# A change to a kernel

A Trainium2 kernel in raw Bass. Each change is traced through the code before it is run; then its result is given, and at the end why.

## The kernel

This version passes the check below. Parts that the changes do not touch are left out, as marked.

~~~python
import itertools
import math
from contextlib import ExitStack
import numpy as np
import concourse.bass as bass
from concourse import mybir
ALU = mybir.AluOpType
ACT = mybir.ActivationFunctionType
AX = mybir.AxisListType
F32 = mybir.dt.float32
I32 = mybir.dt.int32
U32 = mybir.dt.uint32
BF16 = mybir.dt.bfloat16
QUBITS = 6
# ... lines 15 to 80 left out
Z_BLOCK, at = {}, 0
# ... lines 82 to 87 left out
def gather_products(eng, out, tables, n, shape, names, support, base, strides, log):
    def place(index):
        return table_place([(j, names[i]) for j, i in zip(support, index)])
    for first, dims, (low, high), slope in boxes(shape, place):
        at = base + sum(i * s for i, s in zip(first, strides))
        part_out, part_tab = out.ap[0][0], tables.ap[0][0]
        run = [(strides[d] * step, count) for d, count, step in dims]
        o = bass.AP(out.tensor, out.offset + at * n, [[part_out, 128]] + [[s * n, c] for s, c in run] + [[1, n]])
        a = bass.AP(tables.tensor, tables.offset + low * n,
                    [[part_tab, 128]] + [[s[0] * n, c] for s, (_, c) in zip(slope, run)] + [[1, n]])
# ... lines 98 to 104 stand in the diff
    D = qkv_w.shape[1] // 3
    D1 = D - P
    K1 = D1 + 1
    TILES = SEQ // P
    T = TOKENS // P
    E = gate_w.shape[1]
    HID = up_w.shape[1] // E
    HC = HID // P
    SCALE = 1.0 / math.sqrt(D)
    REGION = TOKENS + P
    STEP = 4
# ... lines 116 to 119 left out
    CHUNKS = 2
    CT = T // CHUNKS
    CB = BATCHES // CHUNKS
    GATHERED_LATE = 6
    F = P // TILES
    PU = QUBITS + 1
    UNIT = 2 * QUBITS + 3
    GATE = UNIT + 1
    SHARE, DEST = UNIT + 1, UNIT + 2
    SHIFT = QUBITS + 2
# ... lines 130 to 134 left out
    with ctx:
        def sb(name, shape, dt=F32):
            return ctx.enter_context(nc.sbuf_tensor(name, shape, dt))
        def sem(name):
            return ctx.enter_context(nc.semaphore(name))
# ... lines 140 to 160 left out
        ev = sb("ev", [P, T, F])
        u = sb("u", [P, T, F])
        ident = sb("ident", [P, P])
        ones = sb("ones", [P, P])
        before_f = sb("before_f", [P, P])
        before = sb("before", [P, P], BF16)
        ones_b = sb("ones_b", [P, P], BF16)
# ... lines 168 to 171 left out
        exp_f = sb("exp_f", [P, E])
        pad_rows = sb("pad_rows", [P, REGION // P, F])
# ... lines 174 to 180 stand in the diff
        wg1 = sb("wg1", [D1, E])
        up0 = sb("up0", [P, E, HID])
# ... lines 183 to 187 left out
        lqk0 = sb("lqk0", [P, 2, P])
        lqk1 = sb("lqk1", [D1, 2, P])
# ... lines 190 to 194 left out
        mt1 = sb("mt1", [K1, P])
        spread0 = sb("spread0", [P, E, P])
# ... lines 197 to 205 stand in the diff
        angle_room = [angle_stages[:, :, :, :].rearrange("p a t f -> p (a t f)"), 0]
        def behind(room, pattern, **sizes):
            size = int(np.prod(list(sizes.values())))
# ... lines 209 to 214 stand in the diff
        var1_p = sb("var1_p", [P, CT, E])
# ... lines 216 to 227 stand in the diff
        var2_p = sb("var2_p", [P, TILES, GATE])
# ... lines 229 to 245 left out
        a2t = sb("a2t", [P, P])
        hres = sb("hres", [P, BATCHES, TILES * D])
# ... lines 248 to 257 left out
        xb = sb("xb", [P, RING, STEP, F])
        xe = sb("xe", [P, 2, STEP, E, GATE])
        xt = sb("xt", [P, STEP * P])
        hid = sb("hid", [P, STEP, HC, P])
        y = sb("y", [P, STEP, D])
        bank_a = ctx.enter_context(nc.psum_tensor("bank_a", [P, TILES, 512], F32))
        bank_b = ctx.enter_context(nc.psum_tensor("bank_b", [P, 2, 512], F32))
        bank_c = ctx.enter_context(nc.psum_tensor("bank_c", [P, 512], F32))
        bank_d = ctx.enter_context(nc.psum_tensor("bank_d", [P, 512], F32))
        ids_in = sem("ids_in")
        angles_in = [sem(f"angles_in{c}") for c in range(CHUNKS)]
        small_in = sem("small_in")
# ... lines 270 to 273 left out
        const_done = sem("const_done")
# ... lines 275 to 283 left out
        lift_copied = sem("lift_copied")
# ... lines 285 to 290 stand in the diff
        m2t_copied = sem("m2t_copied")
        gram_done = sem("gram_done")
        up_done = sem("up_done")
        up_copied = sem("up_copied")
        ev_done = sem("ev_done")
        evt_done = sem("evt_done")
        evt_copied = sem("evt_copied")
        t1_done = sem("t1_done")
        t1_read = sem("t1_read")
# ... lines 300 to 313 stand in the diff
        exp_done = sem("exp_done")
        context_done = sem("context_done")
        context_copied = sem("context_copied")
        pv_done = sem("pv_done")
        pu_done = sem("pu_done")
        at_done = sem("at_done")
        at_copied = sem("at_copied")
        t2_done = sem("t2_done")
        t2_copied = sem("t2_copied")
# ... lines 323 to 330 left out
        a2t_done = sem("a2t_done")
        a2t_copied = sem("a2t_copied")
        h2_done = sem("h2_done")
        h2_copied = sem("h2_copied")
# ... lines 335 to 354 left out
        def _(sp):
            sp.dma_start(ids[:, :, :], ids_view).then_inc(ids_in, 16)
            sp.dma_start(lift[:, :, :], emb_two).then_inc(small_in, 16)
# ... lines 358 to 364 stand in the diff
            sp.dma_start(up1[:, :, :], up_w[P:D + 1, :].rearrange("p (e h) -> p e h", e=E)).then_inc(up_in, 16)
            sp.wait_ge(pads_ready, 2)
# ... lines 367 to 369 left out
            sp.dma_start(routed[E * REGION:ROWS, :].rearrange("(p n) f -> p n f", p=P),
                         pad_rows[:, 0:2 * STEP, :]).then_inc(pads_out, 16)
# ... lines 372 to 378 stand in the diff
                sp.dma_start(xb[:, m // STEP % RING, m % STEP, :], routed[bass.ds(row, P), :]
                             ).then_inc(block_in[m // STEP % RING], 16)
            sp.sem_inc(landed, 1)
            sp.wait_ge(scattered, 16 * 2 * T)
            sp.wait_ge(table_done, 1)
            for m in range(RING * STEP):
                load_block(m)
            for m in range(BLOCKS):
                sp.wait_ge(added[m % STEP], 16 * (m // STEP) + 16)
                sp.sem_inc(landed, 1)
                if m + RING * STEP < BLOCKS:
                    load_block(m + RING * STEP)
            sp.wait_ge(h2_out, 16 * BATCHES)
        @block.gpsimd
        def _(pool):
            steps = [0]
            def step(instruction):
                steps[0] += 1
                instruction.then_inc(pool_step, 1)
            def join():
                pool.wait_ge(pool_step, steps[0])
# ... lines 400 to 432 left out
            pool.sem_inc(const_done, 1)
# ... lines 434 to 518 left out
            for m in range(BLOCKS):
# ... lines 520 to 523 left out
                pool.indirect_dma_start(
# ... lines 525 to 527 left out
                    oob_is_err=False, compute_op=ALU.add).then_inc(added[m % STEP], 16)
        @block.vector
        def _(dve):
            steps = [0]
            def step(instruction):
                steps[0] += 1
                instruction.then_inc(dve_step, 1)
            def join():
                dve.wait_ge(dve_step, steps[0])
            def quadrants(dst, src, width, done):
                for j in range(TILES):
                    r = slice(j * F, (j + 1) * F)
                    last = dve.tensor_copy(dst[r, j, :], src[r, 0:width])
                last.then_inc(done, 1)
# ... lines 542 to 556 stand in the diff
            join()
            for i in range(2):
                dve.tensor_scalar(lift[:, i, 0:D], lift[:, i, 0:D], lift_mean[:, i:i + 1], None, ALU.subtract
# ... lines 560 to 562 left out
            dve.tensor_copy(lt1[:, :, :], bank_b[0:K1, :, P:2 * P]).then_inc(lift_copied, 1)
            dve.wait_ge(lifted_done, 1)
            dve.tensor_copy(lqk0[:, :, :], bank_a[:, 0:2, 0:P])
            dve.tensor_copy(lqk1[:, :, :], bank_a[0:D1, 0:2, P:2 * P]).then_inc(lifted_copied, 1)
# ... lines 567 to 572 left out
            join()
            dve.tensor_copy(m2c[:, D:D + 1], raw[:, D:D + 1])
            dve.tensor_scalar(m2c[:, 0:D], m2[:, :], m2_mean[:, 0:1], raw[:, D + 1:D + 2], ALU.subtract, ALU.mult
# ... lines 576 to 586 stand in the diff
                return bass.AP(a.tensor, a.offset, [[a.ap[0][0], m], [P + GATE, E], [1, GATE]])
            dve.tensor_copy(mt0[:, :], bank_c[:, 0:P])
            dve.tensor_copy(mt1[:, :], bank_c[0:K1, P:2 * P])
            dve.tensor_copy(diagonal(spread0, P), bank_c[:, 0:GATE].unsqueeze(1).to_broadcast([P, E, GATE]))
            dve.tensor_copy(diagonal(spread1, K1), bank_c[0:K1, P:P + GATE].unsqueeze(1).to_broadcast([K1, E, GATE])
# ... lines 592 to 597 stand in the diff
                instruction.then_inc(circuit_step, 1)
# ... lines 599 to 666 left out
                def part(c):
                    for q in qubits:
                        k = len(Z_SUPPORT[q])
                        gather_products(dve, z_str, tables, CT, [2] * k, "ZX", Z_SUPPORT[q], Z_BLOCK[q],
                                        [2 ** i for i in range(k)], cstep)
# ... lines 672 to 691 left out
            circuit_parts = (reduce_angles, rotations, bloch_tables, z_coefficients, z_strings_low, z_strings_0,
# ... lines 693 to 695 left out
            def variance1(c):
                dve.wait_ge(t1_done, c + 1)
                dve.tensor_tensor(var1_p[:, :, :], bank_c[:, 0:CT * E].rearrange("p (t f) -> p t f", f=E),
                                  ev[:, c * CT:(c + 1) * CT, 0:E], ALU.mult).then_inc(t1_read, 1)
                dve.wait_ge(t1_read, c + 1)
                step(dve.tensor_reduce(var1_s[:, :], var1_p[:, :, :], AX.X, ALU.add))
                join()
                dve.tensor_scalar(ve1[:, :], var1_s[:, :], 1.0 / D, EPS, ALU.mult, ALU.add).then_inc(var1_done, 1)
            def features(c):
# ... lines 705 to 718 stand in the diff
                                  rinv[:, :].unsqueeze(2).to_broadcast([P, TILES, E]), ALU.mult).then_inc(pu_done, 1)
            def shares(b):
                dve.wait_ge(gap_exp, b + 1)
                step(dve.tensor_scalar(gap_1[:, :], gap_e[:, :], 1.0, None, ALU.add))
                join()
                step(dve.reciprocal(rows[:, b, 0, :, SHARE], gap_1[:, :]))
                join()
                step(dve.tensor_tensor(rows[:, b, 1, :, SHARE], rows[:, b, 0, :, SHARE], gap_e[:, :], ALU.mult))
                join()
                step(dve.tensor_tensor(shared[:, :, :, :], mask[:, b % 2],
                                       rows[:, b, :, :, SHARE:SHARE + 1].to_broadcast([P, 2, TILES, E]), ALU.mult))
                join()
                dve.tensor_tensor(ev[:, b * TILES:(b + 1) * TILES, GATE:GATE + E], shared[:, 0], shared[:, 1], ALU.add
# ... lines 732 to 738 stand in the diff
                step(dve.tensor_reduce(slot_r[:, :, :], slot_e[:, :, :, :], AX.X, ALU.add))
                join()
                dve.scalar_tensor_tensor(slot[:, b], choice[:, b % 2], float(REGION), slot_r[:, :, :],
# ... lines 742 to 748 stand in the diff
                                       ALU.mult))
                join()
                step(dve.tensor_reduce(var2_s[:, :], var2_p[:, :, :], AX.X, ALU.add))
                join()
                dve.tensor_scalar(ve2[:, :], var2_s[:, :], 1.0 / D, EPS, ALU.mult, ALU.add).then_inc(var2_done, 1)
            def route(b):
# ... lines 755 to 772 left out
            def normed(b):
                dve.wait_ge(rs2_done, b + 1)
                dve.tensor_tensor(gap_2[:, :], gap[:, :], rs2[:, :], ALU.mult).then_inc(gap_done, 1)
                step(dve.tensor_tensor(
                    rows[:, b, :, :, 0:UNIT], ev[:, b * TILES:(b + 1) * TILES, 0:UNIT].unsqueeze(1).to_broadcast(
                        [P, 2, TILES, UNIT]),
                    rs2[:, :].unsqueeze(1).unsqueeze(3).to_broadcast([P, 2, TILES, UNIT]), ALU.mult))
# ... lines 780 to 809 stand in the diff
            step(dve.tensor_scalar(nblk_i[:, :], count_i[:, :], 7, None, ALU.arith_shift_right))
            join()
# ... lines 812 to 862 left out
        def _(act):
            def trig(c):
                act.wait_ge(circuit_step, c * CIRCUIT_STEPS + REDUCED)
                act.activation(sine[:, :, :], turned.rearrange("p t f -> p f t"), ACT.Sin).then_inc(trig_done, 1)
                act.wait_ge(circuit_step, c * CIRCUIT_STEPS + REDUCED + 1)
                act.activation(cosine[:, :, :], folded.rearrange("p t f -> p f t"), ACT.Sin,
                               bias=half_pi[:, 0:1], scale=-1.0).then_inc(trig_done, 1)
            def up_copy():
                act.wait_ge(up_done, 1)
                act.copy(up_all[:, :], bank_a[:, 0, 0:HID]).then_inc(up_copied, 1)
# ... lines 873 to 896 stand in the diff
                    act.wait_ge(context_done, b)
# ... lines 898 to 907 stand in the diff
                    act.wait_ge(gates_done, b)
                act.activation(gap_e[:, :], gap_2[:, :], ACT.Exp).then_inc(gap_exp, 1)
            act.wait_ge(dve_step, 1)
# ... lines 911 to 944 stand in the diff
                act.wait_ge(hid_done, s + 1)
                if m >= STEP:
                    act.wait_ge(y_mm, m - STEP + 1)
                act.activation(hid[:, n, :, :], bank_a[:, 0:HC, n * P:(n + 1) * P], ACT.Gelu).then_inc(gelu_done, 1)
            def xt_copy(s):
# ... lines 950 to 952 left out
                act.copy(xt[:, :], bank_d[:, :]).then_inc(xt_copied, 1)
# ... lines 954 to 962 left out
        def _(pe):
            pe.wait_ge(ident_done, 1)
            pe.wait_ge(centered, 2)
            for i in range(2):
                pe.transpose(bank_b[:, i, 0:P], lift[:, i, 0:P], ident[:, :])
                mm = pe.transpose(bank_b[0:K1, i, P:2 * P], lift[:, i, P:D + 1], ident[:, :])
            mm.then_inc(lift_done, 1)
# ... lines 970 to 975 left out
            pe.matmul(bank_a[:, 2, 0:D], lt0[:, 1, :], wqkv0[:, 2 * D:3 * D], start=True, stop=False)
            pe.matmul(bank_a[:, 2, 0:D], lt1[:, 1, :], wqkv1[:, 2 * D:3 * D], start=False, stop=True)
            pe.matmul(bank_a[:, 3, 0:E], lt0[:, 0, :], lt0[:, 0, 0:E], start=True, stop=False)
# ... lines 979 to 988 stand in the diff
            pe.wait_ge(m2t_copied, 1)
            pe.matmul(bank_d[:, 0:GATE], mt0[:, :], mt0[:, 0:GATE], start=True, stop=False)
# ... lines 991 to 996 stand in the diff
                mm = pe.matmul(bank_a[:, 0, 0:HID], spread1[:, e, :], up1[:, e, :], start=False, stop=(e == E - 1))
            mm.then_inc(up_done, 1)
            def flat(tensor, b):
# ... lines 1000 to 1110 stand in the diff
            def a2_transpose(b):
# ... lines 1112 to 1166 stand in the diff
                pe.wait_ge(xe_done, s + 1)
                if s > 0:
                    pe.wait_ge(xt_copied, s)
                for n in range(STEP):
                    mm = pe.transpose(bank_d[:, n * P:(n + 1) * P],
                                      xe[:, s % 2, n, :, :].rearrange("p e f -> p (e f)"), ident[:, :])
                mm.then_inc(xt_done, 1)
            def up_proj(s):
# ... lines 1175 to 1177 left out
                for c in range(HC):
                    mm = pe.matmul(bank_a[:, c, :], up_all[:, c * P:(c + 1) * P], xt[:, :], start=True, stop=True)
                mm.then_inc(hid_done, 1)
            def down_proj(m):
# ... lines 1182 to 1185 left out
                for c in range(HC):
                    mm = pe.matmul(bank_b[:, m % 2, 0:D], hid[:, m % STEP, c, :], down[:, bass.ds(first + c * D, D)],
                                   start=(c == 0), stop=(c == HC - 1))
                mm.then_inc(y_mm, 1)
# ... lines 1190 to 1202 left out
def kernel(x, L0_tok_quantum_params, L0_tok_post_w, L0_tok_post_b, L0_attn_W_qkv, L0_attn_b_qkv, L0_ffn_Wg,
# ... lines 1204 to 1210 left out
    tiles = x.shape[1] // 128
    wide = 128 // tiles
    unit = 2 * QUBITS + 3
    emb_two = np.zeros((tiles, wide, 2, embed + 1), np.float32)
# ... lines 1215 to 1218 left out
    emb_raw = np.zeros((tiles, wide, embed + 2), np.float32)
    emb_raw[:, 0:QUBITS, 0:embed] = np.asarray(L0_tok_post_w).T
    emb_raw[:, QUBITS, 0:embed] = L0_tok_post_b
# ... lines 1222 to 1235 stand in the diff
            embed + 1, experts * hidden),
        "down_w": np.asarray(L0_ffn_W2).reshape(experts, hidden // 128, 128, embed).transpose(2, 0, 1, 3).reshape(
# ... lines 1238 to 1249 left out
~~~

## The check

Each version is built for the chip and then run in the instruction-level simulator with its race detector on. The run must end, and the outputs must be finite and agree with the reference within bounds. A version can fail by a data race, a semaphore race, a deadlock, NaN or inf, wrong values, a read of memory that it has not written, or a refusal by the build. The simulator fills memory that was never written with NaN and refuses most reads of bytes that still belong to an earlier tile. The race detector takes semaphore waits and drains, with what follows from them, as order. Queue order serves between TensorE's matmuls and transposes, except in the row-tile case below; on another engine it does not order a compute instruction's write after an earlier compute instruction's read, whatever the distance. It also counts as data races, when nothing orders them, two engines on one PSUM bank and 32-partition quadrant, reads included; two matmuls from different row tiles of one tiling mode into one bank and quadrant; and two Pool instructions in which different Q7 cores both read or both write the same 16 partitions, the cores being counted from each operand's start partition. A wait on an engine's compute instruction covers its earlier compute instructions. Most reads of SBUF or PSUM bytes last written under another tensor's name are refused, padding included.

## Change 1, to the kernel above

~~~diff
--- before.py
+++ after.py
@@ -98,7 +98,7 @@
         b = bass.AP(tables.tensor, tables.offset + (128 + high) * n,
                     [[part_tab, 128]] + [[s[1] * n, c] for s, (_, c) in zip(slope, run)] + [[1, n]])
         log(eng.tensor_tensor(o, a, b, ALU.mult))
-def build(nc, token_ids, angles, emb_two, emb_raw, one_at, qkv_w, gate_w, up_w, down_w, out):
+def build(nc, token_ids, angles, emb_two, emb_raw, qkv_w, gate_w, up_w, down_w, out):
     P = 128
     TOKENS = token_ids.shape[0] * token_ids.shape[1]
     BATCHES, SEQ = token_ids.shape
@@ -174,7 +174,6 @@
         gelu_ahead = sb("gelu_ahead", [P, 1])
         lift = sb("lift", [P, 2, D + 1])
         raw = sb("raw", [P, D + 2])
-        one_sb = sb("one_sb", [P, P])
         wqkv0 = sb("wqkv0", [P, 3 * D])
         wqkv1 = sb("wqkv1", [K1, 3 * D])
         wg0 = sb("wg0", [P, E])
@@ -197,9 +196,8 @@
         spread1 = sb("spread1", [K1, E, P])
         var1_w = sb("var1_w", [P, TILES, E])
         var2_w = sb("var2_w", [P, TILES, GATE + E])
-        key_w = sb("key_w", [P, P])
-        query_w = sb("query_w", [P, P])
-        merge_w = sb("merge_w", [P, F])
+        score_d = sb("score_d", [F, E, E])
+        score_w = sb("score_w", [P, E, E])
         h2_w = sb("h2_w", [P, TILES, D])
         up_all = sb("up_all", [P, HID])
         string_room = [string_stages[:, :, :].rearrange("p k t -> p (k t)"), 0]
@@ -209,6 +207,10 @@
             room[1] += size
             return room[0][:, room[1] - size:room[1]].rearrange(pattern, **sizes)
         down = behind(string_room, "p (k d) -> p (k d)", k=E * HC, d=D)
+        up_room = [up0[:, :, :].rearrange("p e h -> p (e h)"), 0]
+        u_rep = behind(up_room, "p (r j g f) -> p r j g f", r=2, j=TILES, g=TILES, f=F)
+        w_rep = behind(up_room, "p (r j g f) -> p r j g f", r=2, j=TILES, g=TILES, f=F)
+        w_part = behind(up_room, "p (t a b) -> p t a b", t=CT, a=E, b=E)
         ge = behind(angle_room, "p (e m) -> p e m", e=E, m=BLOCKS)
         ge_w = behind(angle_room, "p (e m) -> p e m", e=E - 1, m=BLOCKS)
         ev_t = sb("ev_t", [P, CB * P])
@@ -216,12 +218,13 @@
         var1_s = sb("var1_s", [P, CT])
         ve1 = sb("ve1", [P, CT])
         rs1 = sb("rs1", [P, CT])
-        ut = sb("ut", [P, 2, P])
-        keys_t = sb("keys_t", [P, SEQ])
-        u2t = sb("u2t", [P, P])
+        w = sb("w", [P, T, F])
+        nmax = sb("nmax", [P, 2, TILES])
+        wt = sb("wt", [P, 2, P])
+        keys_t = sb("keys_t", [P, 2, SEQ])
         queries_t = sb("queries_t", [P, SEQ])
         prob = sb("prob", [P, TILES, SEQ])
-        context_t = sb("context_t", [P, SEQ])
+        context_t = sb("context_t", [P, P])
         rinv = sb("rinv", [P, TILES])
         at = sb("at", [P, P])
         t2 = sb("t2", [P, TILES, GATE + E])
@@ -285,6 +288,8 @@
         lifted_done = sem("lifted_done")
         lifted_copied = sem("lifted_copied")
         score_done = sem("score_done")
+        score_spread = sem("score_spread")
+        score_rep = sem("score_rep")
         weights_done = sem("weights_done")
         m2_centered = sem("m2_centered")
         m2t_done = sem("m2t_done")
@@ -300,14 +305,16 @@
         var1_done = sem("var1_done")
         rs1_done = sem("rs1_done")
         u_done = sem("u_done")
-        ut_done = sem("ut_done")
-        ut_copied = sem("ut_copied")
+        reps_clear = sem("reps_clear")
+        u_rep_done = sem("u_rep_done")
+        w_done = sem("w_done")
         keys_done = sem("keys_done")
         keys_copied = sem("keys_copied")
+        wt_done = sem("wt_done")
+        wt_copied = sem("wt_copied")
         s_done = sem("s_done")
         max_done = sem("max_done")
-        u2t_done = sem("u2t_done")
-        u2t_copied = sem("u2t_copied")
+        w_rep_done = sem("w_rep_done")
         queries_done = sem("queries_done")
         queries_copied = sem("queries_copied")
         st_done = sem("st_done")
@@ -358,7 +365,6 @@
             sp.dma_start(wqkv0[:, :], qkv_w[0:P, :]).then_inc(small_in, 16)
             sp.dma_start(wqkv1[:, :], qkv_w[P:D + 1, :]).then_inc(small_in, 16)
             sp.dma_start(raw[:, :], emb_raw).then_inc(small_in, 16)
-            sp.dma_start(one_sb[:, :], one_at).then_inc(small_in, 16)
             sp.dma_start(wg0[:, :], gate_w[0:P, :]).then_inc(small_in, 16)
             sp.dma_start(wg1[:, :], gate_w[P:D, :]).then_inc(small_in, 16)
             sp.dma_start(up0[:, :, :], up_w[0:P, :].rearrange("p (e h) -> p e h", e=E)).then_inc(up_in, 16)
@@ -372,7 +378,7 @@
             sp.wait_ge(ev_done, CHUNKS)
             sp.dma_start(down[:, :], down_w).then_inc(down_in, 16)
             for b in range(BATCHES):
-                sp.wait_ge(h2_copied, b + 1)
+                sp.wait_ge(h2_copied, 2 * b + 2)
                 sp.dma_start(out_view[b], hres[:, b, :]).then_inc(h2_out, 16)
             def load_block(m):
                 row = sp.value_load(t_i[0:1, 0, m:m + 1], min_val=0, max_val=ROWS - P)
@@ -542,15 +548,17 @@
             step(dve.memset(half_pi[:, :], math.pi / 2))
             step(dve.memset(ev[:, :, :], 0.0))
             step(dve.memset(u[:, :, :], 0.0))
+            step(dve.memset(w[:, :, :], 0.0))
+            step(dve.memset(score_d[:, :, :], 0.0))
             step(dve.memset(bloch[:, :, 0, :], 1.0))
             for weights in (var1_w, var2_w, h2_w, spread0, spread1):
                 step(dve.memset(weights[:, :, :], 0.0))
             join()
             step(dve.memset(ev[:, :, QUBITS:QUBITS + 1], 1.0))
             step(dve.memset(ev[:, :, UNIT:UNIT + 1], 1.0))
-            step(dve.memset(u[:, :, PU:PU + 1], 1.0))
+            step(dve.memset(u[:, :, PU:SHIFT + 1], 1.0))
             dve.wait_ge(ident_done, 1)
-            dve.wait_ge(small_in, 16 * 7)
+            dve.wait_ge(small_in, 16 * 6)
             step(dve.tensor_reduce(lift_sum[:, :], lift[:, :, 0:D], AX.X, ALU.add))
             join()
             step(dve.tensor_scalar(lift_mean[:, :], lift_sum[:, :], 1.0 / D, None, ALU.mult))
@@ -576,11 +584,8 @@
                               ).then_inc(m2_centered, 1)
             quadrants(h2_w, m2, D, weights_done)
             dve.wait_ge(score_done, 1)
-            dve.scalar_tensor_tensor(query_w[:, :], bank_b[:, 0, 0:P], SCALE, one_sb[:, :], ALU.mult, ALU.add
-                                     ).then_inc(weights_done, 1)
-            dve.tensor_scalar(key_w[:, :], bank_b[:, 1, 0:P], SCALE, None, ALU.mult).then_inc(weights_done, 1)
-            dve.tensor_reduce(merge_w[:, :], ident[:, :].rearrange("p (j f) -> p f j", f=F), AX.X, ALU.add
-                              ).then_inc(weights_done, 1)
+            dve.tensor_tensor(score_d[0:E, :, :], bank_b[0:E, 0, 0:E].unsqueeze(2).to_broadcast([E, E, E]),
+                              ident[0:E, 0:E].unsqueeze(1).to_broadcast([E, E, E]), ALU.mult).then_inc(score_spread, 1)
             dve.wait_ge(m2t_done, 1)
             def diagonal(tensor, m):
                 a = tensor[:, :, :]
@@ -592,6 +597,13 @@
                             ).then_inc(m2t_copied, 1)
             dve.wait_ge(gram_done, 1)
             quadrants(var2_w, bank_d, GATE + E, weights_done)
+            dve.wait_ge(score_rep, 1)
+            dve.tensor_scalar(score_w[:, :, :], bank_b[:, 1, 0:E * E].rearrange("p (a b) -> p a b", a=E), SCALE, None,
+                              ALU.mult).then_inc(weights_done, 1)
+            dve.wait_ge(up_done, 1)
+            step(dve.memset(u_rep, 0.0))
+            step(dve.memset(w_rep, 0.0))
+            join()
             csteps = [0]
             def cstep(instruction):
                 csteps[0] += 1
@@ -705,14 +717,35 @@
                 dve.wait_ge(rs1_done, c + 1)
                 dve.tensor_tensor(u[:, c * CT:(c + 1) * CT, 0:PU], ev[:, c * CT:(c + 1) * CT, 0:PU],
                                   rs1[:, :].unsqueeze(2).to_broadcast([P, CT, PU]), ALU.mult).then_inc(u_done, 1)
-            def row_max(b):
-                for h in range(2):
-                    dve.wait_ge(s_done, 2 * b + h + 1)
-                    dve.tensor_reduce(u[:, b * TILES + 2 * h:b * TILES + 2 * h + 2, SHIFT],
-                                      bank_a[:, 2 * h:2 * h + 2, :], AX.X, ALU.max, negate=True).then_inc(max_done, 1)
+            def products(c):
+                dve.wait_ge(u_done, c + 1)
+                tiles = slice(c * CT, (c + 1) * CT)
+                step(dve.tensor_tensor(w_part, u[:, tiles, 0:E].unsqueeze(2).to_broadcast([P, CT, E, E]),
+                                       score_w[:, :, :].unsqueeze(1).to_broadcast([P, CT, E, E]), ALU.mult))
+                join()
+                dve.tensor_reduce(w[:, tiles, 0:E], w_part, AX.X, ALU.add).then_inc(w_done, 1)
+            def spread_u(b):
+                if b >= 2:
+                    dve.wait_ge(keys_done, b - 1)
+                dve.tensor_copy(u_rep[:, b % 2, :, :, 0:SHIFT + 1],
+                                u[:, b * TILES:(b + 1) * TILES, 0:SHIFT + 1].unsqueeze(2).to_broadcast(
+                                    [P, TILES, TILES, SHIFT + 1])).then_inc(u_rep_done, 1)
+            def row_max(b, h):
+                dve.wait_ge(s_done, 2 * b + h + 1)
+                dve.tensor_reduce(nmax[:, b % 2, 2 * h:2 * h + 2], bank_a[:, 0:2, :], AX.X, ALU.max, negate=True
+                                  ).then_inc(max_done, 1)
+            def spread_w(b):
+                dve.wait_ge(w_done, b // CB + 1)
+                if b >= 2:
+                    dve.wait_ge(queries_done, b - 1)
+                dve.tensor_copy(w_rep[:, b % 2, :, :, 0:E],
+                                w[:, b * TILES:(b + 1) * TILES, 0:E].unsqueeze(2).to_broadcast([P, TILES, TILES, E]))
+                dve.wait_ge(max_done, 2 * b + 2)
+                dve.tensor_copy(w_rep[:, b % 2, :, :, SHIFT],
+                                nmax[:, b % 2, :].unsqueeze(2).to_broadcast([P, TILES, TILES])).then_inc(w_rep_done, 1)
             def context(b):
                 dve.wait_ge(pv_done, b + 1)
-                pu = bank_c[:, 0:TILES * E].rearrange("p (j f) -> p j f", f=E)
+                pu = bank_c[:, 0:P].rearrange("p (j f) -> p j f", f=F)[:, :, 0:E]
                 step(dve.reciprocal(rinv[:, :], pu[:, :, PU]))
                 join()
                 dve.tensor_tensor(ev[:, b * TILES:(b + 1) * TILES, PU:UNIT], pu,
@@ -732,7 +765,7 @@
                                   ).then_inc(gates_done, 1)
             def slots(b):
                 dve.wait_ge(rank_done, b + 1)
-                rank = bank_a[:, 1, P:P + TILES * E].rearrange("p (j e) -> p j e", e=E)
+                rank = bank_c[:, P:P + TILES * E].rearrange("p (j e) -> p j e", e=E)
                 dve.tensor_tensor(slot_e[:, :, :, :], mask[:, b % 2],
                                   rank.unsqueeze(1).to_broadcast([P, 2, TILES, E]), ALU.mult).then_inc(rank_read, 1)
                 dve.wait_ge(rank_read, b + 1)
@@ -742,7 +775,7 @@
                                          ALU.mult, ALU.add).then_inc(slot_done, 1)
             def variance2(b):
                 dve.wait_ge(t2_done, b + 1)
-                dve.tensor_copy(t2[:, :, :], bank_a[:, 1, 0:TILES * (GATE + E)].rearrange("p (j f) -> p j f", j=TILES)
+                dve.tensor_copy(t2[:, :, :], bank_c[:, 2 * P:2 * P + TILES * (GATE + E)].rearrange("p (j f) -> p j f", j=TILES)
                                 ).then_inc(t2_copied, 1)
                 dve.wait_ge(t2_copied, b + 1)
                 step(dve.tensor_tensor(var2_p[:, :, :], t2[:, :, 0:GATE], ev[:, b * TILES:(b + 1) * TILES, 0:GATE],
@@ -780,30 +813,39 @@
             dve.wait_ge(const_done, 1)
             variance1(0)
             features(0)
-            row_max(0)
-            for part in circuit_parts[0:3]:
-                part(1)
-            for i in range(BATCHES + 2):
+            products(0)
+            for i in range(-2, BATCHES + 2):
+                if i + 2 < BATCHES and i != 2:
+                    spread_u(i + 2)
+                if 1 <= i <= BATCHES:
+                    context(i - 1)
+                if i >= 2:
+                    shares(i - 2)
+                    slots(i - 2)
+                if 0 <= i + 1 < BATCHES:
+                    row_max(i + 1, 1)
+                    spread_w(i + 1)
+                if 1 <= i <= BATCHES:
+                    variance2(i - 1)
+                if i == 2:
+                    variance1(1)
+                    features(1)
+                    products(1)
+                    spread_u(4)
+                if 1 <= i <= BATCHES:
+                    route(i - 1)
+                    normed(i - 1)
+                if i + 2 < BATCHES:
+                    row_max(i + 2, 0)
+                if i == -1:
+                    for part in circuit_parts[0:3]:
+                        part(1)
                 if i == 0:
                     for part in circuit_parts[3:6]:
                         part(1)
                 if i == 1:
                     for part in circuit_parts[6:]:
                         part(1)
-                if 1 <= i <= BATCHES:
-                    context(i - 1)
-                if i >= 2:
-                    shares(i - 2)
-                    slots(i - 2)
-                if i == 2:
-                    variance1(1)
-                    features(1)
-                if 1 <= i <= BATCHES:
-                    variance2(i - 1)
-                    route(i - 1)
-                    normed(i - 1)
-                if i + 1 < BATCHES:
-                    row_max(i + 1)
             dve.wait_ge(count_done, 1)
             step(dve.tensor_scalar(count_i[:, :], bank_a[:, 0, 0:E], float(P - 1), None, ALU.add))
             join()
@@ -873,24 +915,21 @@
             def evt_copy(c):
                 act.wait_ge(evt_done, c + 1)
                 act.copy(ev_t[:, :], bank_d[:, :]).then_inc(evt_copied, 1)
-            def ut_copy(b):
-                act.wait_ge(ut_done, b + 1)
-                act.copy(ut[:, b % 2, :], bank_d[:, 0:P]).then_inc(ut_copied, 1)
             def keys_copy(b):
                 act.wait_ge(keys_done, b + 1)
-                act.copy(keys_t[:, :].rearrange("p (j t) -> p j t", j=TILES), bank_a[:, :, 0:P]).then_inc(keys_copied, 1)
-            def u2t_copy(b):
-                act.wait_ge(u2t_done, b + 1)
-                act.copy(u2t[:, :], bank_d[:, 0:P]).then_inc(u2t_copied, 1)
+                act.copy(keys_t[:, b % 2, :], bank_d[:, :]).then_inc(keys_copied, 1)
+            def wt_copy(b):
+                act.wait_ge(wt_done, b + 1)
+                act.copy(wt[:, b % 2, :], bank_a[:, 3, 0:P]).then_inc(wt_copied, 1)
             def queries_copy(b):
                 act.wait_ge(queries_done, b + 1)
-                act.copy(queries_t[:, :].rearrange("p (j t) -> p j t", j=TILES), bank_a[:, :, 0:P]).then_inc(queries_copied, 1)
+                act.copy(queries_t[:, :], bank_d[:, :]).then_inc(queries_copied, 1)
             def at_copy(b):
                 act.wait_ge(at_done, b + 1)
-                act.copy(at[:, :], bank_d[:, 0:P]).then_inc(at_copied, 1)
+                act.copy(at[:, :], bank_a[:, 3, 0:P]).then_inc(at_copied, 1)
             def a2t_copy(b):
                 act.wait_ge(a2t_done, b + 1)
-                act.copy(a2t[:, :], bank_d[:, 0:P]).then_inc(a2t_copied, 1)
+                act.copy(a2t[:, :], bank_a[:, 3, 0:P]).then_inc(a2t_copied, 1)
             def softmax(b, h):
                 act.wait_ge(st_done, 2 * b + h + 1)
                 if b > 0:
@@ -898,10 +937,10 @@
                 act.activation(prob[:, 2 * h:2 * h + 2, :], bank_b[:, :, :], ACT.Exp).then_inc(exp_done, 1)
             def context_copy(b):
                 act.wait_ge(context_done, b + 1)
-                act.copy(context_t[:, :], bank_c[:, :]).then_inc(context_copied, 1)
-            def h2_copy(b):
-                act.wait_ge(h2_done, b + 1)
-                act.copy(hres[:, b, :].rearrange("p (h f) -> p h f", h=2), bank_a[:, 2:4, 0:2 * D]).then_inc(h2_copied, 1)
+                act.copy(context_t[:, :], bank_d[:, 0:P]).then_inc(context_copied, 1)
+            def h2_copy(b, h):
+                act.wait_ge(h2_done, 2 * b + h + 1)
+                act.copy(hres[:, b, 2 * h * D:2 * (h + 1) * D], bank_a[:, 2, 0:2 * D]).then_inc(h2_copied, 1)
             def gap_exponent(b):
                 act.wait_ge(gap_done, b + 1)
                 if b > 0:
@@ -911,34 +950,33 @@
             trig(0)
             up_copy()
             evt_copy(0)
-            ut_copy(0)
-            keys_copy(0)
-            ut_copy(1)
-            trig(1)
-            for i in range(BATCHES + 2):
-                if i < BATCHES:
-                    u2t_copy(i)
+            for i in range(-2, BATCHES + 2):
+                if 0 <= i < BATCHES:
                     queries_copy(i)
+                if i + 2 < BATCHES and i != 2:
+                    wt_copy(i + 2)
+                if 0 <= i < BATCHES:
+                    softmax(i, 0)
                 if 1 <= i <= BATCHES:
                     at_copy(i - 1)
                 if i >= 2:
                     a2t_copy(i - 2)
+                    h2_copy(i - 2, 0)
                 if i == 2:
                     evt_copy(1)
-                if i < BATCHES:
-                    softmax(i, 0)
+                    wt_copy(4)
+                if i + 2 < BATCHES:
+                    keys_copy(i + 2)
+                if i == -1:
+                    trig(1)
+                if 0 <= i < BATCHES:
+                    softmax(i, 1)
                 if i >= 2:
-                    h2_copy(i - 2)
-                if i < BATCHES:
-                    softmax(i, 1)
-                if i + 1 < BATCHES:
-                    keys_copy(i + 1)
+                    h2_copy(i - 2, 1)
                 if 1 <= i <= BATCHES:
                     gap_exponent(i - 1)
-                if i < BATCHES:
+                if 0 <= i < BATCHES:
                     context_copy(i)
-                if i + 2 < BATCHES:
-                    ut_copy(i + 2)
             act.activation(gelu_ahead[:, :], half_pi[:, 0:1], ACT.Gelu)
             def gelu(m):
                 s, n = divmod(m, STEP)
@@ -979,10 +1017,8 @@
             pe.matmul(bank_a[:, 3, 0:E], lt1[0:D1, 0, :], lt1[0:D1, 0, 0:E], start=False, stop=True
                       ).then_inc(lifted_done, 1)
             pe.wait_ge(lifted_copied, 1)
-            for i in range(2):
-                pe.matmul(bank_b[:, i, 0:P], lqk0[:, i, :], lqk0[:, 1 - i, :], start=True, stop=False)
-                mm = pe.matmul(bank_b[:, i, 0:P], lqk1[:, i, :], lqk1[:, 1 - i, :], start=False, stop=True)
-            mm.then_inc(score_done, 1)
+            pe.matmul(bank_b[:, 0, 0:P], lqk0[:, 0, :], lqk0[:, 1, :], start=True, stop=False)
+            pe.matmul(bank_b[:, 0, 0:P], lqk1[:, 0, :], lqk1[:, 1, :], start=False, stop=True).then_inc(score_done, 1)
             pe.wait_ge(m2_centered, 1)
             pe.transpose(bank_c[:, 0:P], m2c[:, 0:P], ident[:, :])
             pe.transpose(bank_c[0:K1, P:2 * P], m2c[:, P:D + 1], ident[:, :]).then_inc(m2t_done, 1)
@@ -991,6 +1027,10 @@
             pe.matmul(bank_d[:, 0:GATE], mt1[0:D1, :], mt1[0:D1, 0:GATE], start=False, stop=True)
             pe.matmul(bank_d[:, GATE:GATE + E], mt0[:, :], wg0[:, :], start=True, stop=False)
             pe.matmul(bank_d[:, GATE:GATE + E], mt1[0:D1, :], wg1[:, :], start=False, stop=True).then_inc(gram_done, 1)
+            pe.wait_ge(score_spread, 1)
+            pe.wait_ge(const_done, 1)
+            pe.matmul(bank_b[:, 1, 0:E * E], ones[0:F, :], score_d[:, :, :].rearrange("p a b -> p (a b)"),
+                      start=True, stop=True).then_inc(score_rep, 1)
             pe.wait_ge(up_in, 32)
             for e in range(E):
                 pe.matmul(bank_a[:, 0, 0:HID], spread0[:, e, :], up0[:, e, :], start=(e == 0), stop=False)
@@ -1000,111 +1040,118 @@
                 return tensor[:, b * TILES:(b + 1) * TILES, :].rearrange("p j f -> p (j f)")
             def ev_transpose(c):
                 pe.wait_ge(ev_done, c + 1)
+                if c == 1:
+                    pe.wait_ge(queries_copied, 3)
                 for k in range(CB):
                     mm = pe.transpose(bank_d[:, k * P:(k + 1) * P], flat(ev, c * CB + k), ident[:, :])
                 mm.then_inc(evt_done, 1)
             def ev_gram(c):
                 pe.wait_ge(evt_copied, c + 1)
+                if c == 1:
+                    pe.wait_ge(t2_copied, 2)
                 for k in range(CB):
                     mm = pe.matmul(bank_c[:, k * TILES * E:(k + 1) * TILES * E], ev_t[:, k * P:(k + 1) * P],
                                    var1_w[:, :, :].rearrange("p j f -> p (j f)"), start=True, stop=True)
                 mm.then_inc(t1_done, 1)
-            def u_transpose(b):
-                pe.wait_ge(u_done, b // CB + 1)
+            def keys(b):
+                pe.wait_ge(u_rep_done, b + 1)
                 if b == 0:
                     pe.wait_ge(evt_copied, 1)
                 if b == 1:
-                    pe.wait_ge(ut_copied, 1)
-                if b == 2:
-                    pe.wait_ge(u2t_copied, 1)
+                    pe.wait_ge(keys_copied, 1)
+                if b >= 2:
+                    pe.wait_ge(queries_copied, b - 1)
+                if b == 4:
+                    pe.wait_ge(evt_copied, 2)
+                for j in range(TILES):
+                    mm = pe.transpose(bank_d[:, j * P:(j + 1) * P],
+                                      u_rep[:, b % 2, j, :, :].rearrange("p g f -> p (g f)"), ident[:, :])
+                mm.then_inc(keys_done, 1)
+            def factor(b):
+                pe.wait_ge(w_done, b // CB + 1)
+                if b > 0:
+                    pe.wait_ge(wt_copied, b)
                 if b == 3:
                     pe.wait_ge(at_copied, 1)
+                if b == 4:
+                    pe.wait_ge(at_copied, 2)
                 if b >= 4:
-                    pe.wait_ge(a2t_copied, b - 3)
-                if b == 4:
-                    pe.wait_ge(evt_copied, 2)
-                pe.transpose(bank_d[:, 0:P], flat(u, b), ident[:, :]).then_inc(ut_done, 1)
-            def keys(b):
-                pe.wait_ge(ut_copied, b + 1)
+                    pe.wait_ge(a2t_copied, b - 4 if b > 4 else 1)
+                pe.transpose(bank_a[:, 3, 0:P], flat(w, b), ident[:, :]).then_inc(wt_done, 1)
+            def queries(b):
+                pe.wait_ge(w_rep_done, b + 1)
                 if b == 0:
-                    pe.wait_ge(up_copied, 1)
+                    pe.wait_ge(keys_copied, 2)
                 if b > 0:
-                    pe.wait_ge(queries_copied, b)
-                if b >= 2:
-                    pe.wait_ge(t2_copied, b - 1)
-                if b >= 3:
-                    pe.wait_ge(h2_copied, b - 2)
+                    pe.wait_ge(context_copied, b)
                 for j in range(TILES):
-                    r = slice(j * F, (j + 1) * F)
-                    mm = pe.matmul(bank_a[:, j, 0:P], key_w[r, :], ut[r, b % 2, :], start=True, stop=True)
-                mm.then_inc(keys_done, 1)
-            def scores(b):
-                pe.wait_ge(keys_copied, b + 1)
-                for j in range(TILES):
-                    r = slice(j * F, (j + 1) * F)
-                    mm = pe.matmul(bank_a[:, j, :], ut[r, b % 2, :], keys_t[r, :], start=True, stop=True)
-                    if j % 2:
-                        mm.then_inc(s_done, 1)
-            def u2_transpose(b):
-                pe.wait_ge(max_done, 2 * b + 2)
-                pe.wait_ge(ut_copied, min(b + 2, BATCHES))
-                if b >= 3:
-                    pe.wait_ge(a2t_copied, b - 2)
-                pe.transpose(bank_d[:, 0:P], flat(u, b), ident[:, :]).then_inc(u2t_done, 1)
-            def queries(b):
-                pe.wait_ge(u2t_copied, b + 1)
-                for j in range(TILES):
-                    r = slice(j * F, (j + 1) * F)
-                    mm = pe.matmul(bank_a[:, j, 0:P], query_w[r, :], u2t[r, :], start=True, stop=True)
+                    mm = pe.transpose(bank_d[:, j * P:(j + 1) * P],
+                                      w_rep[:, b % 2, j, :, :].rearrange("p g f -> p (g f)"), ident[:, :])
                 mm.then_inc(queries_done, 1)
-            def scores_t(b, h):
-                if h == 0:
-                    pe.wait_ge(queries_copied, b + 1)
-                    if b > 0:
-                        pe.wait_ge(exp_done, 2 * b)
-                else:
-                    pe.wait_ge(exp_done, 2 * b + 1)
-                for k in range(2):
-                    r = slice((2 * h + k) * F, (2 * h + k + 1) * F)
-                    mm = pe.matmul(bank_b[:, k, :], u2t[r, :], queries_t[r, :], start=True, stop=True)
-                mm.then_inc(st_done, 1)
+            def both_scores(bt, bs, h):
+                if 0 <= bt < BATCHES:
+                    pe.wait_ge(queries_copied, bt + 1)
+                    if 2 * bt + h > 0:
+                        pe.wait_ge(exp_done, 2 * bt + h)
+                if 0 <= bs < BATCHES:
+                    pe.wait_ge(keys_copied, bs + 1)
+                    pe.wait_ge(wt_copied, bs + 1)
+                    if 2 * bs + 1 - h > 0:
+                        pe.wait_ge(max_done, 2 * bs + 1 - h)
+                for n in range(2):
+                    if 0 <= bt < BATCHES:
+                        k = 2 * h + n
+                        r = slice(k * F, (k + 1) * F)
+                        mm = pe.matmul(bank_b[:, n, :], keys_t[r, bt % 2, k * P:(k + 1) * P], queries_t[r, :],
+                                       start=True, stop=True)
+                        if n == 1:
+                            mm.then_inc(st_done, 1)
+                    if 0 <= bs < BATCHES:
+                        j = 2 * (1 - h) + n
+                        r = slice(j * F, (j + 1) * F)
+                        mm = pe.matmul(bank_a[:, n, :], wt[r, bs % 2, :], keys_t[r, bs % 2, :], start=True, stop=True)
+                        if n == 1:
+                            mm.then_inc(s_done, 1)
             def context(b):
                 pe.wait_ge(exp_done, 2 * b + 2)
-                if b > 0:
-                    pe.wait_ge(pu_done, b)
+                if b + 2 < BATCHES:
+                    pe.wait_ge(keys_copied, b + 3)
                 for k in range(TILES):
-                    mm = pe.matmul(bank_c[k * F:(k + 1) * F, :], u[:, b * TILES + k, :], prob[:, k, :], start=True, stop=True)
+                    for j in range(TILES):
+                        mm = pe.matmul(bank_d[j * F:(j + 1) * F, 0:P], u[:, b * TILES + k, :], prob[:, k, j * P:(j + 1) * P],
+                                       start=(k == 0), stop=(k == TILES - 1), skip_group_check=True)
                 mm.then_inc(context_done, 1)
             def merged(b):
                 pe.wait_ge(context_copied, b + 1)
-                for j in range(TILES):
-                    mm = pe.matmul(bank_c[:, j * E:(j + 1) * E], context_t[:, j * P:(j + 1) * P], merge_w[:, 0:E],
-                                   start=True, stop=True)
-                mm.then_inc(pv_done, 1)
+                if b > 0:
+                    pe.wait_ge(t2_copied, b)
+                if b == 2:
+                    pe.wait_ge(t1_read, 2)
+                pe.transpose(bank_c[:, 0:P], context_t[:, :], ident[:, :]).then_inc(pv_done, 1)
             def a_transpose(b):
                 pe.wait_ge(pu_done, b + 1)
-                pe.wait_ge(u2t_copied, min(b + 2, BATCHES))
-                if b + 1 >= BATCHES:
+                pe.wait_ge(wt_copied, min(b + 4, BATCHES) if b != 1 else 4)
+                if b >= 2:
                     pe.wait_ge(a2t_copied, b - 1)
-                pe.transpose(bank_d[:, 0:P], flat(ev, b), ident[:, :]).then_inc(at_done, 1)
+                pe.transpose(bank_a[:, 3, 0:P], flat(ev, b), ident[:, :]).then_inc(at_done, 1)
             def gram(b):
                 pe.wait_ge(at_copied, b + 1)
                 if b > 0:
                     pe.wait_ge(rank_read, b)
-                pe.matmul(bank_a[:, 1, 0:TILES * (GATE + E)], at[:, :], var2_w[:, :, :].rearrange("p j f -> p (j f)"),
-                          start=True, stop=True).then_inc(t2_done, 1)
+                pe.matmul(bank_c[:, 2 * P:2 * P + TILES * (GATE + E)], at[:, :],
+                          var2_w[:, :, :].rearrange("p j f -> p (j f)"), start=True, stop=True).then_inc(t2_done, 1)
             def ranks(b):
                 pe.wait_ge(mask_done, b + 1)
                 pe.wait_ge(t2_copied, b + 1)
-                pe.wait_ge(queries_copied, min(b + 3, BATCHES))
+                pe.wait_ge(pu_done, min(b + 2, BATCHES))
                 at_col = P
-                pe.matmul(bank_a[:, 1, at_col:at_col + TILES * E], before[:, :],
+                pe.matmul(bank_c[:, at_col:at_col + TILES * E], before[:, :],
                           both[:, b, 0:TILES, :].rearrange("p j e -> p (j e)"), start=True, stop=False, skip_group_check=True)
-                pe.matmul(bank_a[:, 1, at_col:at_col + TILES * E], ones_b[:, :],
+                pe.matmul(bank_c[:, at_col:at_col + TILES * E], ones_b[:, :],
                           both[:, b, TILES:TILES + 1, :].to_broadcast([P, TILES, E]), start=False, stop=False,
                           skip_group_check=True)
                 for j in range(1, TILES):
-                    mm = pe.matmul(bank_a[:, 1, at_col + j * E:at_col + TILES * E], ones_b[:, :],
+                    mm = pe.matmul(bank_c[:, at_col + j * E:at_col + TILES * E], ones_b[:, :],
                                    both[:, b, 0:TILES - j, :].rearrange("p j e -> p (j e)"), start=False,
                                    stop=(j == TILES - 1), skip_group_check=True)
                 mm.then_inc(rank_done, 1)
@@ -1112,55 +1159,43 @@
                 pe.wait_ge(gates_done, b + 1)
                 pe.wait_ge(at_copied, min(b + 2, BATCHES))
                 pe.transpose(bank_d[:, 0:P], flat(ev, b), ident[:, :]).then_inc(a2t_done, 1)
-            def residual(b):
+            def residual(b, h):
                 pe.wait_ge(a2t_copied, b + 1)
-                if b > 0:
-                    pe.wait_ge(h2_copied, b)
-                for j in range(TILES):
-                    mm = pe.matmul(bank_a[:, 2 + j // 2, j % 2 * D:(j % 2 + 1) * D], a2t[:, :], h2_w[:, j, :],
-                                   start=True, stop=True)
+                if 2 * b + h > 0:
+                    pe.wait_ge(h2_copied, 2 * b + h)
+                for n in range(2):
+                    mm = pe.matmul(bank_a[:, 2, n * D:(n + 1) * D], a2t[:, :], h2_w[:, 2 * h + n, :], start=True, stop=True)
                 mm.then_inc(h2_done, 1)
-            pe.wait_ge(weights_done, 6)
+            pe.wait_ge(weights_done, 4)
             ev_transpose(0)
             ev_gram(0)
-            u_transpose(0)
-            keys(0)
-            scores(0)
-            u_transpose(1)
-            for i in range(BATCHES + 2):
-                if i < BATCHES:
-                    u2_transpose(i)
+            for i in range(-2, BATCHES + 2):
+                if 0 <= i < BATCHES:
                     queries(i)
+                if 1 <= i <= BATCHES:
+                    merged(i - 1)
+                if i + 2 < BATCHES and i != 2:
+                    factor(i + 2)
+                both_scores(i, i + 1, 0)
                 if 1 <= i <= BATCHES:
                     a_transpose(i - 1)
                 if i >= 2:
+                    ranks(i - 2)
                     a2_transpose(i - 2)
-                if i == 2:
-                    pe.wait_ge(a2t_copied, 1)
-                    ev_transpose(1)
-                    pe.wait_ge(pu_done, 2)
-                    ev_gram(1)
-                if i < BATCHES:
-                    scores_t(i, 0)
-                if i >= 2:
-                    ranks(i - 2)
+                    residual(i - 2, 0)
                 if 1 <= i <= BATCHES:
                     gram(i - 1)
+                if i == 2:
+                    ev_transpose(1)
+                    ev_gram(1)
+                    factor(4)
+                if i + 2 < BATCHES:
+                    keys(i + 2)
+                both_scores(i, i + 2, 1)
                 if i >= 2:
-                    residual(i - 2)
-                if i < BATCHES:
-                    scores_t(i, 1)
-                if i + 1 < BATCHES:
-                    keys(i + 1)
-                    scores(i + 1)
-                if i == 2:
-                    pe.wait_ge(t1_read, 2)
-                if i < BATCHES:
+                    residual(i - 2, 1)
+                if 0 <= i < BATCHES:
                     context(i)
-                if i + 2 < BATCHES:
-                    u_transpose(i + 2)
-                if i < BATCHES:
-                    merged(i)
             pe.matmul(bank_a[:, 0, 0:E], ones_b[:, :], both[:, BATCHES, TILES, :], start=True, stop=True
                       ).then_inc(count_done, 1)
             def block_transposes(s):
@@ -1222,14 +1257,11 @@
     emb_raw[:, unit, embed] = 1.0
     emb_raw[:, 0:unit, embed + 1] = 1.0
     emb_raw[:, unit + 1:unit + 1 + experts, 0:embed] = L0_ffn_b2
-    one_at = np.zeros((tiles, wide, tiles, wide), np.float32)
-    one_at[:, QUBITS + 2, :, QUBITS + 1] = 1.0
     arrays = {
         "token_ids": x,
         "angles": np.ascontiguousarray(L0_tok_quantum_params).reshape(vocab, ANGLES),
         "emb_two": emb_two.reshape(128, 2, embed + 1),
         "emb_raw": emb_raw.reshape(128, embed + 2),
-        "one_at": one_at.reshape(128, 128),
         "qkv_w": np.concatenate([L0_attn_W_qkv, np.asarray(L0_attn_b_qkv)[None]], 0),
         "gate_w": np.ascontiguousarray(L0_ffn_Wg),
         "up_w": np.concatenate([L0_ffn_W1, np.asarray(L0_ffn_b1)[:, None]], 1).transpose(1, 0, 2).reshape(
~~~

### Trace

1. Hunks in order.
   - `one_at`/`one_sb` are removed, and the `small_in` wait drops from 7 to 6.
   - `key_w`, `query_w`, `merge_w` give way to `score_d`, `score_w`. New views `u_rep`, `w_rep`, `w_part` lie over `up0`.
   - New buffers are `w`, `nmax [P,2,TILES]` and `wt [P,2,P]`; `keys_t` becomes `[P,2,SEQ]`; `context_t` shrinks to `[P,P]`.
   - Semaphores: `ut_*` and `u2t_*` go; `score_spread`, `score_rep`, `reps_clear`, `u_rep_done`, `w_done`, `w_rep_done`, `wt_*` come.
   - `h2_copied` now counts two per batch.
   - DVE setup adds memsets, the diagonal `score_d`, and memsets over `up0` after `up_done`. DVE body adds `products`, `spread_u`, `spread_w`, half-wise `row_max`, and moves ranks and t2 to bank_c.
   - ACT: keys and queries come from bank_d; `wt`, `at` and `a2t` from `bank_a[:, 3, 0:P]`; `h2_copy` is per half.
   - PE: one score matmul, `score_rep`, `factor`, transposes for keys and queries, `both_scores`, column-tiled `context`, a transposing `merged`, `residual` per half. All three loops start at -2.

2. Setup counts. The DMAs left on `small_in` are lift, wqkv0, wqkv1, raw, wg0 and wg1: 6 × 16 matches `16 * 6`. `weights_done` was 6; three increments leave (query_w, key_w, merge_w) and score_w adds one, giving 4 as in `pe.wait_ge(weights_done, 4)`. Closed.

3. Is the new score weight the right way round? Before, a query u and a key v gave sum u[k] M[k,m] v[m], with M in `bank_b[:, 0]`. Now score_d[p,a,b] = M[p,a]·δ(p,b). The ones matmul sums p, so score_w[a,b] = SCALE·M[b,a], and w[a] = sum over b of u[b]·M[b,a]. Scores are w·u over keys, which is the same form. `ones[0:F]` is guarded by `const_done`. Rows 8 to 31 of `score_d` are zeroed by the memset. Closed.

4. Can the memset of `u_rep` overtake readers of `up0`? `dve.wait_ge(up_done, 1)` follows the last up matmul, and a wait on an engine's compute instruction covers its earlier compute instructions. The later `join()` also covers `score_w`. `w_part` in `products(1)` follows the `w_done` wait inside `spread_w`. Three views need 2048 + CT·64 elements; HID is not printed, so no sum is formed.

5. `context`: `bank_d[j*F:(j+1)*F, 0:P]` accumulates over k with `start=(k == 0)`. The Trainium skill's PSUM page says a first matmul clears the bits of its bank in the quadrants it writes; each j owns one quadrant, so the interleaved groups do not disturb each other. Closed.

6. First trips of the loops.
   - PE i=-2: `factor(0)`, `keys(0)`, first-half scores of batch 0, s_done 1.
   - PE i=-1: `factor(1)`; second half after max_done 1, s_done 2; `keys(1)`; first half of batch 1 after max_done 2, s_done 3.
   - DVE: `row_max(0,0)`, `row_max(0,1)`, `spread_w(0)`, `row_max(1,0)`, in the same order.
   - ACT: `wt_copy(0)`, `keys_copy(0)`, `wt_copy(1)`, `keys_copy(1)`, `trig(1)`.
   - No cycle. The up result in bank_a bank 0 is protected, since `up_copy()` precedes `evt_copy(0)` on ACT and `keys(0)` waits `evt_copied`.

7. Do two slots of `keys_t` suffice? At i=0 ACT runs `softmax(0, 0)`, `keys_copy(2)`, `softmax(0, 1)`. `keys_copy(2)` writes `keys_t[:, 0, :]`. PE then runs `both_scores(0, 2, 1)`, which first does `pe.wait_ge(keys_copied, 3)`, then reads `keys_t[r, bt % 2, k * P:(k + 1) * P]` with bt=0, k=2 and 3. Slot 0 now holds batch 2. So key tiles 2 and 3 of batch 0 are scored with batch 2's keys, while the shift and `u` belong to batch 0.

8. Is that also a race? `keys_copy(2)` waits keys_done 3, and PE issues `keys(2)` after all earlier reads of slot 0; PE then waits for the copy. Every access is ordered, so the result is finite but stale-by-design. The same happens for each i from 0 to BATCHES-3. How far small scores move the output is unclear from this alone.

9. `a2_transpose` against its copy. The diff leaves `pe.transpose(bank_d[:, 0:P], flat(ev, b), ident[:, :]).then_inc(a2t_done, 1)` as a context line, while `a2t_copy` became `act.copy(a2t[:, :], bank_a[:, 3, 0:P])`. What lies in `bank_a[:, 3, 0:P]` then? At i=2 PE does `factor(4)` only later; its last write there is `a_transpose(1)`. So `a2t` for batch 0 gets `ev` of batch 1, taken before batch 1's gates. `residual(0, h)` multiplies this by `h2_w`, and `h2_copy` sends it to `hres[:, 0]`, from which SP's DMA sends it to `out_view[0]`. Every batch up to BATCHES-2 gets its neighbour's features. The last batch, at i=BATCHES+1, gets its own batch but the transpose made before `shares` wrote the gate columns.

10. Does step 9 raise a race or NaN sooner? The bank_a bank 3 read follows `a2t_done`, after `a_transpose(1)`, and `at_copy(1)` is earlier on ACT. The next writer, `factor(4)`, waits `a2t_copied` 1; later `factor(b)` waits b-4. The bank_d write at i follows `queries_copied` i+1, waited in `both_scores(i, i + 1, 0)`; at i=BATCHES it follows `context_copied`, waited by `merged`. Bytes read were written by PE, so no NaN.

11. Remaining banks. bank_c: `merged(b)` waits `t2_copied` b, `ranks` waits pu_done b+2, `gram` waits rank_read b, `ev_gram(1)` waits t2_copied 2, `merged(2)` waits t1_read 2. bank_a banks 0 and 1 and bank_b wait `max_done` and `exp_done`, which also order the changing row tiles. `nmax` slot reuse: `row_max(b,0)` waits s_done of b, issued after `queries(b-2)` waited `w_rep_done`. `residual` waits h2_copied 2b+h, and SP waits 2b+2.

12. Middle trip i=2 for a hang: `ranks(0)` needs pu_done 2 from `context(1)`; `a2_transpose(0)` needs gates_done 1 from `shares(0)` and at_copied 2; `slots(0)` needs rank_done 1; `variance2(1)` needs `gram(1)`; then `variance1(1)`, `products(1)` and `factor(4)` follow `ev_gram(1)`. Each has its producer earlier in its queue.

13. Weighing. Two faults are certain on every schedule: `a2t` copied from a bank that its transpose did not write, and the second half of the transposed scores reading replaced keys. Both are ordered and finite. The first alone puts another batch's features into most output rows, far beyond a bound, so the run should end and the comparison should fail.

Verdict before the run: it gives wrong values (chance of passing: 3 in 100).

### Result

The version deadlocked.

~~~text
DeadlockException: Deadlock detected!
simulate(): machine quiescent with 12 timeline(s) still parked — deadlock:
  Core 0: ACT waits for PE, PE waits for ACT.
  Core 0: ACT is stuck at I-3979 (TensorCopy, kernel.py:923): wt_done (Sem144) is 3 and must be >= 4. PE I-4576 (Matmult, kernel.py:1080) would add 1, but PE is stuck at it; 4 more instructions would add to it.
  Core 0: PE is stuck at I-4576 (Matmult, kernel.py:1080): at_copied (Sem158) is 0 and must be >= 1. ACT I-3984 (TensorCopy, kernel.py:929) would add 1, but comes 3 instructions after I-3979, where ACT is stuck; 7 more instructions would add to it.
  Core 0: PL is stuck at I-1497 (TensorTensor, kernel.py:498): var2_done (Sem161) is 0 and must be >= 1. DVE I-3149 (TensorScalarPtr, kernel.py:786) would add 1, but comes 7 instructions after I-3136, where DVE is stuck; 7 more instructions would add to it.
  Core 0: SP is st
~~~

## Trying a fix

The message has ACT at `wt_copy(3)`, needing `wt_done` 4 and holding 3, and PE at its producer, the transpose of `factor(3)`, needing `at_copied` 1 and holding 0. PE runs `factor(3)` in trip i=1 before `a_transpose(0)`, so the `if b == 3:` wait is circular; ACT also has `at_copy(0)` three instructions later. The PL line is a consequence, and the SP line is cut. The previous writer of `bank_a[:, 3, 0:P]` is `factor(2)`, which `wt_copied` 3 already covers, so the wait only has to go. `factor(4)` does come after `a_transpose(1)` and keeps its waits. Steps 7 and 9 found two further faults: `a2_transpose` must write the bank that `a2t_copy` reads, and three batches of keys must live at once. The third slot can lie over `spread0`, dead after `up_done`.

~~~diff
--- before.py
+++ after.py
@@ -223,4 +223,5 @@
         wt = sb("wt", [P, 2, P])
         keys_t = sb("keys_t", [P, 2, SEQ])
+        keys_ring = [keys_t[:, 0, :], keys_t[:, 1, :], spread0[:, 0:TILES, :].rearrange("p e f -> p (e f)")]
         queries_t = sb("queries_t", [P, SEQ])
         prob = sb("prob", [P, TILES, SEQ])
@@ -918,5 +919,5 @@
             def keys_copy(b):
                 act.wait_ge(keys_done, b + 1)
-                act.copy(keys_t[:, b % 2, :], bank_d[:, :]).then_inc(keys_copied, 1)
+                act.copy(keys_ring[b % 3], bank_d[:, :]).then_inc(keys_copied, 1)
             def wt_copy(b):
                 act.wait_ge(wt_done, b + 1)
@@ -1072,6 +1073,4 @@
                 if b > 0:
                     pe.wait_ge(wt_copied, b)
-                if b == 3:
-                    pe.wait_ge(at_copied, 1)
                 if b == 4:
                     pe.wait_ge(at_copied, 2)
@@ -1103,5 +1102,5 @@
                         k = 2 * h + n
                         r = slice(k * F, (k + 1) * F)
-                        mm = pe.matmul(bank_b[:, n, :], keys_t[r, bt % 2, k * P:(k + 1) * P], queries_t[r, :],
+                        mm = pe.matmul(bank_b[:, n, :], keys_ring[bt % 3][r, k * P:(k + 1) * P], queries_t[r, :],
                                        start=True, stop=True)
                         if n == 1:
@@ -1110,5 +1109,5 @@
                         j = 2 * (1 - h) + n
                         r = slice(j * F, (j + 1) * F)
-                        mm = pe.matmul(bank_a[:, n, :], wt[r, bs % 2, :], keys_t[r, bs % 2, :], start=True, stop=True)
+                        mm = pe.matmul(bank_a[:, n, :], wt[r, bs % 2, :], keys_ring[bs % 3][r, :], start=True, stop=True)
                         if n == 1:
                             mm.then_inc(s_done, 1)
@@ -1159,5 +1158,5 @@
                 pe.wait_ge(gates_done, b + 1)
                 pe.wait_ge(at_copied, min(b + 2, BATCHES))
-                pe.transpose(bank_d[:, 0:P], flat(ev, b), ident[:, :]).then_inc(a2t_done, 1)
+                pe.transpose(bank_a[:, 3, 0:P], flat(ev, b), ident[:, :]).then_inc(a2t_done, 1)
             def residual(b, h):
                 pe.wait_ge(a2t_copied, b + 1)
~~~

In trip 1 `factor(3)` needs only counts that earlier trips supply. `a2_transpose` already waits for `at_copied`, and the `a2t_copied` waits of `factor` and `a_transpose` guard its new bank. `keys_copy(i + 2)` now replaces batch i-1, whose last read precedes `keys(i + 2)` on PE. No space is added. The risks are that a left-out line still uses `spread0`, and that a race in trips beyond the deadlock was hidden. The printed waits show none, so a pass is likelier than not. Chance of passing: 80 in 100.

The patched version passed the check.

The run confirms that the deadlock is gone and that the outputs agree; the patched version was not run on a chip. The patch cures the fault by dropping a circular wait, and gives up no overlap or part of the change. The `a2_transpose` and `keys_ring` hunks mend faults read from the code, but no run tested either alone. A third slot in `keys_t` itself would also serve, if SBUF has room, which the printed lines do not settle.

## Why change 1 failed

The rule that decides the case comes from the code and the message: each engine takes its waits in its own queue order, so a wait whose producer stands later on the same queue, directly or through another engine, can never be met. Before the change, `u_transpose(3)` carried the same wait safely, because it was issued late in its trip, after `a_transpose(0)`.

On a chip (not run) the same semaphores would hang; the Trainium skill's page on debugging hangs names unsatisfiable waits as a usual cause.

The trace in hindsight. Step 12 went wrong. It hand-ran i=2 for a hang, and step 6 ran only i=-2 and i=-1, so trip i=1, the only one that issues `factor(3)`, was never traced. Step 12's closing "Each has its producer earlier in its queue" holds for the waits it lists, but was taken as clearing the loop, and step 13 said "the run should end".

The diff prints the `b == 3` wait in `factor`, and the call `factor(i + 2)` above `a_transpose(i - 1)`. Substituting i=1 shows the cycle.

Steps 7 and 9 stand as real second faults by the code. Step 7's wrong reads already happen in trip i=0, which PE has passed when it parks, but the run hangs before any output is compared; step 9's fault needs `a2_transpose(0)` in trip i=2, which is never reached. The patched version has neither: its keys rotate through three slots indexed `b % 3`, and `a2_transpose` writes `bank_a[:, 3, 0:P]`. No run showed either fault by itself.

To carry over. When a change moves a helper earlier in an unrolled software pipeline, substitute the exact trip of every `if b == ...` wait and check that its producer, followed back through the other engines' waits, does not depend on an instruction later on the waiting engine's own queue. Hand-running the first trips and one middle trip does not cover such one-off waits.
